# A change to a kernel

A Trainium2 kernel in raw Bass. Each change is traced through the code before it is run; then its result is given, and at the end why.

## The inputs

The reference program's inputs, by name, type and shape:

~~~text
x: float32 [8, 112, 256]
ctx_512: float32 [8, 375, 128]
mask_BxSxS_ik0: int32 [8, 112, 112]
mask_Bx1xS2_if1: int32 [8, 1, 375]
L0_xattn_Wq: float32 [256, 256]
L0_xattn_bq: float32 [256]
L0_xattn_Wk: float32 [128, 256]
L0_xattn_bk: float32 [256]
L0_xattn_Wv: float32 [128, 256]
L0_xattn_bv: float32 [256]
L0_xattn_Wo: float32 [256, 256]
L0_xattn_bo: float32 [256]
L1_xattn_Wq: float32 [256, 256]
L1_xattn_bq: float32 [256]
L1_xattn_Wk: float32 [128, 256]
L1_xattn_bk: float32 [256]
L1_xattn_Wv: float32 [128, 256]
L1_xattn_bv: float32 [256]
L1_xattn_gamma: float32 [256]
L1_xattn_beta: float32 [256]
L2_xattn_Wq: float32 [256, 256]
L2_xattn_bq: float32 [256]
L2_xattn_Wk: float32 [128, 256]
L2_xattn_bk: float32 [256]
L2_xattn_Wv: float32 [128, 256]
L2_xattn_bv: float32 [256]
L2_xattn_Wo: float32 [256, 256]
L2_xattn_bo: float32 [256]
L3_xattn_norm_g: float32 [256]
L3_xattn_norm_b: float32 [256]
L3_xattn_sa_kv: float32 [6, 256, 2048]
L3_xattn_sa_q: float32 [6, 256, 1024]
L3_xattn_sa_ow: float32 [6, 1024, 256]
L3_xattn_sa_ob: float32 [6, 256]
L3_xattn_ca_kv: float32 [6, 128, 2048]
L3_xattn_ca_q: float32 [6, 256, 1024]
L3_xattn_ca_ow: float32 [6, 1024, 256]
L3_xattn_ca_ob: float32 [6, 256]
L3_xattn_ff_w1: float32 [6, 256, 1024]
L3_xattn_ff_b1: float32 [6, 1024]
L3_xattn_ff_w2: float32 [6, 1024, 256]
L3_xattn_ff_b2: float32 [6, 256]
L3_xattn_pre_g: float32 [6, 256]
L3_xattn_pre_b: float32 [6, 256]
~~~

## The kernel

This version passes the check below. Parts that the changes do not touch are left out, as marked.

~~~python
import concourse.bass as bass
from concourse import mybir
from contextlib import ExitStack
def attention_layers(nc, x, ctx_nat, ctx_tr, self_mask, ctx_mask, front, dec, out):
    f32, f32r, i32 = mybir.dt.float32, mybir.dt.float32r, mybir.dt.int32
    ALU, ACT, AX = mybir.AluOpType, mybir.ActivationFunctionType, mybir.AxisListType
    ds = bass.ds
    B, S, E = x.shape
    _, S2, C = ctx_nat.shape
    L, _, HDIM = dec["sa_q"].shape
    P = 128
    EK = E // P
    D = 64
    H = HDIM // D
    HC = HDIM // P
    FC = dec["ff_w1"].shape[2] // P
    NB = 2
    PAIRS = B // NB
# ... lines 19 to 21 left out
    G = 4
# ... lines 23 to 25 left out
    V2 = HDIM // 512
# ... lines 27 to 30 left out
    NU = PAIRS
    assert B == NU * NB and NU % 2 == 0
    FRONT_TR = ("proj0", "sum0")
    IN_PARTS = [(l, name) for l in range(L) for name in ("sa_v", "sa_q", "sa_k")]
    LAYER_ROUNDS = EK * len(IN_PARTS) // L
    ITERATION_ROUNDS = 2
    FRONT = {"proj0": 14 * NU - 3 * NU // 2, "proj1": 14 * NU, "score0": 3 * NU, "score1": 3 * NU, "tr0": 2 * NU,
             "tr1": 2 * NU, "sum0": 3 * NU + 3 * NU // 2, "sum1": 3 * NU, "stats": NU, "tn": NU, "resid": 2 * NU, "negmax": 3 * NB * NU,
             "exp": 3 * NB * NU, "prob": 3 * NB * NU, "rtotal": 0, "turned": 0, "dve": (4 * NB + 2) * NU, "pool": NU, "high": 0, "tn_high": 0, "norm": 0}
    SELF_MASKED = -1.0e30
# ... lines 41 to 46 stand in the diff
    CV_FILLS = HALF // 2
    CA_OUT = Q_END + CV_FILLS
    FF_OUT = CA_OUT + 1 + FC // 2
    PROBS = 6
    ROWS = H * S
    TB = ROWS // P
    NT = NB * TB
    HALVES = 4
    HT = NT // HALVES
# ... lines 56 to 64 left out
    KEY_STEPS = {t: c for c, t in enumerate((1, 2, 3, 4, 6, 7, 9, 10))}
    QUERY_STEPS = {t: c for c, t in enumerate((14, 16, 17, 19, 21, 23, NT, NT + 2))}
    SUM_STEPS = {HT * m + t: (m, i) for m in range(HALVES - 1) for i, t in enumerate((11, 13, 15))}
    SUM_STEPS.update({NT + 4 + i: (HALVES - 1, i) for i in range(PIECES)})
    TAKE_STEPS = {HT * m + 16: m for m in range(HALVES - 2)}
    SCORE_0 = NT + 1
    END = NT + 4 + PIECES
    SUM_Q = 2
    SUM_BANKS = ("sum0", "sum1", "tr0", "tr1")
    BEFORE_SUMS = {"sum0": 1 + HALF, "sum1": 1 + HALF, "tr0": QC_FILLS, "tr1": QC_FILLS}
    MAIN = {"proj0": V2 + QC_FILLS + HC + CV_FILLS + 1 + FC // 2 + 1, "proj1": FF_OUT + 1, "score0": (SG + NT) // 2,
# ... lines 76 to 82 left out
    FRONT_LOOP, START, MAIN_LOOP = range(3)
    class Place:
        def __init__(self, part, it=0):
            self.part, self.it, self.n = part, it, {}
            self.self_0 = NT if part == 2 else 0
            self.tr_0 = QC_FILLS + HALVES if part == 2 else 0
        def base(self, name):
            if self.part == FRONT_LOOP:
                return 0
            if self.part == START:
                return FRONT[name]
            return FRONT[name] + BETWEEN.get(name, 0) + self.it * MAIN[name]
        def at(self, name, k):
            return self.base(name) + k
        def emptied(self, name, k):
            return self.base(name) + k + 1
        def next(self, name):
            self.n[name] = self.n.get(name, 0) + 1
            return self.n[name] - 1
        def check(self):
            want = (FRONT, BETWEEN, MAIN)[self.part]
            for name, n in self.n.items():
                assert n == want[name], (name, n, want[name])
# ... lines 106 to 114 left out
    with scope:
# ... lines 116 to 126 left out
        t_all = sb("t_all", [S, B, E])
# ... lines 128 to 215 left out
        banks = {n: scope.enter_context(nc.psum_tensor(n, [P, 512], f32))
                 for n in ("proj0", "proj1", "score0", "score1", "tr0", "tr1", "sum0", "sum1")}
        ready = {n: sem(f"{n}_ready") for n in banks}
        taken = {n: sem(f"{n}_taken") for n in banks if "score" not in n}
# ... lines 220 to 229 left out
        smask_used = sem("smask_used")
        cbias_written = sem("cbias_written")
        loaded = {n: sem(f"{n}_loaded") for n in
# ... lines 233 to 251 left out
        tn_high_ready = sem("tn_high_ready")
        tn_low_ready = sem("tn_low_ready")
# ... lines 254 to 263 left out
        def _(sp):
            def load_pair_x(u):
                sp.dma_start(ftw[u][:, :, :], x[ds(u * NB, NB)].rearrange("b s e -> s b e")).then_inc(x_loaded, 16)
            def load_pair_fmask(u):
                sp.dma_start(fcmask[u], ctx_mask[ds(u * NB, NB)].partition_broadcast(P)).then_inc(fmask_loaded, 16)
            def load_pair_ctx4(p):
                whole = KB - 1
                for g in range(GROUPS):
# ... lines 272 to 275 left out
                    sp.dma_start(ctx4[g * R:g * R + KEYS[whole], :, whole, :],
                                 ctx_nat[ds(p * NB, NB), whole * R:S2].rearrange("b k c -> k b c")).then_inc(ctx_loaded, 16)
# ... lines 278 to 280 left out
            def load_pair_smask(p):
                sp.dma_start(smask[:, :, :], self_mask[ds(p * NB, NB)].rearrange("b q k -> q b k")).then_inc(smask_loaded, 16)
            def load_pair_cmask(p):
                sp.dma_start(cmask[:, :, :], ctx_mask[ds(p * NB, NB)].partition_broadcast(P)).then_inc(cmask_loaded, 16)
# ... lines 285 to 287 left out
            def load_first(o, which, name):
                sp.dma_start(o, chunks(whole_of[which], 0)).then_inc(loaded[name], 16)
            def load_raw(r):
# ... lines 291 to 295 left out
                sp.dma_start(stage[:, 1, :], whole_of[which][l, k * P:(k + 1) * P, :]).then_inc(loaded["stage"], 16)
# ... lines 297 to 299 left out
            def load_w_o(l):
                sp.dma_start(w_o[:, :, :], chunks(dec["sa_ow"], l)).then_inc(loaded["w_o"], 16)
            def load_ca(l):
                sp.dma_start(c_kT[:, :, :], chunks(dec["ca_kT"], l)).then_inc(loaded["c_kT"], 16)
                sp.dma_start(c_v[:, :], dec["ca_kv"][ds(l, 1), :, HDIM:2 * HDIM].rearrange("o c n -> c (o n)"))\
                    .then_inc(loaded["c_v"], 16)
            def load_c_q_o(l):
                sp.dma_start(c_q[:, :, :], chunks(dec["ca_q"], l)).then_inc(loaded["c_q"], 16)
                sp.dma_start(c_o[:, :, :], chunks(dec["ca_ow"], l)).then_inc(loaded["c_o"], 16)
            def load_ff(l):
                sp.dma_start(f_1[:, :, :], chunks(dec["ff_w1"], l)).then_inc(loaded["f_1"], 16)
                sp.dma_start(f_2[:, :, :], chunks(dec["ff_w2"], l)).then_inc(loaded["f_2"], 16)
            def load_small(l):
                sp.dma_start(f_b1[:, :], dec["ff_b1"][ds(l, 1)].rearrange("o p k -> p (o k)")).then_inc(loaded["small"], 16)
                for n, name in enumerate(("pre_g", "pre_b")):
                    sp.dma_start(pre[:, n, :], dec[name][ds(l, 1)].rearrange("o p k -> p (o k)"))\
                        .then_inc(loaded["small"], 16)
                sp.dma_start(o_bias[:, 2, :], dec["ff_b2"][ds(l, 1)].partition_broadcast(S)).then_inc(loaded["small"], 16)
            def load_out_bias(n, name, l):
                sp.dma_start(o_bias[:, n, :], dec[name][ds(l, 1)].partition_broadcast(S)).then_inc(loaded[name], 16)
# ... lines 320 to 342 left out
            load_pair_smask(0)
            for u in range(NU):
                load_pair_fmask(u)
            load_first(w_vq[:, 1, :, :], "sa_q", "first_w_q")
# ... lines 347 to 357 left out
            load_first(stage[:, :, :], "sa_k", "first_w_k")
            sp.wait_ge(taken["proj1"], Place(START).emptied("proj1", 0))
# ... lines 360 to 363 left out
            sp.wait_ge(ready["proj1"], Place(START).at("proj1", HC))
            load_raw(LAYER_ROUNDS)
            for it in range(L * PAIRS):
                at = Place(MAIN_LOOP, it)
                l, p = it // PAIRS, it % PAIRS
# ... lines 369 to 376 stand in the diff
                    sp.wait_ge(ready["proj1"], at.at("proj1", SA_OUT + 1))
                    load_w_o(l + 1)
# ... lines 379 to 382 left out
                    sp.wait_ge(resid_ready, at.at("resid", 2))
                    load_out_bias(1, "ca_ob", l + 1)
# ... lines 385 to 393 stand in the diff
                load_pair_ctx4(next_p)
                if new_layer:
                    load_ca(l + 1)
# ... lines 397 to 403 stand in the diff
        def _(pool):
            pool.memset(ident[:, :], 0.0).then_inc(setup_ids, 1)
# ... lines 406 to 428 left out
            def parts_of_weights(r):
                pool.wait_ge(loaded["stage"], 16 * (r + 1))
# ... lines 431 to 434 left out
            def load_parts(it, which, name):
                l = min(it // PAIRS, L - 1)
                pool.wait_ge(parts_stored, 16 * LAYER_ROUNDS * (l + 1))
                o = w_kf_parts if which == "sa_k" else w_vq_parts
                pool.dma_start(o[:, :, :, :], stored_parts[l, which]).then_inc(loaded[name], 16)
            at = Place(FRONT_LOOP)
            for u in range(NU):
                name = FRONT_TR[u % 2]
                pool.wait_ge(ready[name], at.at(name, u // 2 + 1))
# ... lines 444 to 448 left out
            for u in range(NU):
                name = FRONT_TR[u % 2]
                before = {"proj0": 9 * NU - NU, "sum0": 2 * NU + NU}[name]
                pool.wait_ge(ready[name], at.at(name, before + u // 2 + 1))
# ... lines 453 to 460 left out
            def normalise_group(at, g):
                k = at.self_0 + g
                pr = prob[0:S, k % PROBS, :].rearrange("p (h k) -> p h k", h=G)
                pool.wait_ge(rtotal_ready, at.at("rtotal", k + 1))
                pool.tensor_tensor(pr, pr, rtotal[0:S, G * g:G * g + G].unsqueeze(2).broadcast_to([S, G, S]), ALU.mult)\
                    .then_inc(prob_ready, 1)
            at = Place(START)
            for i in range(2 * NB):
                inverse_deviation(at)
            for g in range(SG):
                normalise_group(at, g)
                if g == 2:
                    pool.wait_ge(ready["proj1"], at.at("proj1", HC + V2))
                    load_parts(0, "sa_v", "w_v")
            at.check()
            for l in range(L):
                for p in range(PAIRS):
                    it = l * PAIRS + p
                    at = Place(MAIN_LOOP, it)
                    rounds = rounds_in(it)
                    pool.wait_ge(loaded["sa_ob"], (l + 1) * 16)
# ... lines 482 to 488 stand in the diff
                    pool.wait_ge(pool_step, at.at("pool", at.next("pool") + 1))
# ... lines 490 to 495 left out
                        inverse_deviation(at)
# ... lines 497 to 504 stand in the diff
                        row = prob[:, i % PROBS, 0:S2]
                        pool.wait_ge(rtotal_ready, at.at("rtotal", i + 1))
                        pool.tensor_tensor(row, row, rtotal[:, G * SG + i:G * SG + i + 1].broadcast_to([P, S2]),
                                           ALU.mult).then_inc(prob_ready, 1)
# ... lines 509 to 522 stand in the diff
                        inverse_deviation(at)
                    normalise_group(at, 7)
                    at.check()
        @block.tensor
        def _(pe):
            def fill(at, name):
                if name in taken:
                    pe.wait_ge(taken[name], at.emptied(name, at.next(name)))
                return banks[name]
            def done(ins, name):
                ins.then_inc(ready[name], 1)
            def transposes_of(at, a, name="proj0"):
# ... lines 535 to 545 left out
            def out_rows(at, stationary, weights, written=0, slots=("proj1",), between=None):
                counts = dict(at.n)
                for b in range(NB):
                    if between and b == 1:
                        between()
# ... lines 551 to 555 left out
                    for k, (a, w) in enumerate(terms):
                        if written and b == 0:
                            name, fills = f"proj{k // written % 2}", len(terms) // 2 // written
                            pe.wait_ge(taken[name], at.emptied(name, counts[name] - fills + k // written // 2 + 1))
# ... lines 560 to 565 left out
            for n in range(3):
                before = at.n.get("proj1", 0)
                pe.wait_ge(front_loaded[n], 16 * FRONT_DMAS[n])
                for u in range(NU):
                    if n == 1:
                        pe.wait_ge(taken["proj1"], at.emptied("proj1", before - NU + u + 1))
# ... lines 572 to 576 left out
                def front_query(u):
                    name = FRONT_TR[u % 2]
                    pe.wait_ge(taken[name], at.emptied(name, turned_to[name] + u // 2 + 1))
# ... lines 580 to 587 left out
                def front_scores(u):
                    for b in range(NB):
                        for name in start:
                            pe.wait_ge(taken[name], at.emptied(name, start[name] + (1 + NB) * u + 2 + b))
# ... lines 592 to 631 left out
                for u in range(NU):
                    for b in range(NB):
                        if n != 1:
                            pe.wait_ge(taken[f"tr{b}"], at.emptied(f"tr{b}", before.get(f"tr{b}", 0) + u + 1))
# ... lines 636 to 639 left out
                for u in range(NU):
                    for b in range(NB):
                        pe.wait_ge(taken[f"sum{b}"], at.emptied(f"sum{b}", before.get(f"sum{b}", 0) + u + 1))
# ... lines 643 to 654 left out
                if n != 1:
                    for u in range(NU):
                        pe.wait_ge(taken["proj0"], at.emptied("proj0", before["proj0"] + u + 1))
                        out_rows(at, [faT[u][:, e, :] for e in range(EK)], [fwo[n][:, e, :] for e in range(EK)])
            at.check()
            pe.wait_ge(taken["proj1"], Place(START).emptied("proj1", 0))
# ... lines 661 to 677 left out
            def emptied(at, *names):
                for name in names:
                    pe.wait_ge(taken[name], at.emptied(name, at.n[name]))
            def values(at, banks_of_values, tokens=(tnT_next_high, tnT_next_high, tnT_next_low),
                       weights_of=[w_vq_parts[:, n, :, :] for n in (0, 1, 0)]):
                for i in banks_of_values:
                    b, n = i // V2, i % V2
                    col = n * 512
                    project(at, f"proj{n % 2}", [a[:, k, b * S:(b + 1) * S] for a in tokens for k in range(EK)],
                            [w[:, k, col:col + 512] for w in weights_of for k in range(EK)])
            OUT_SLOTS = ("sum1", "proj1")
            def self_scores(at, duo):
                b, c = heads_of(duo)
                pe.wait_ge(negmax_ready, at.at("negmax", at.self_0 + 2 * duo))
                for n in range(G):
                    for h in range(2):
                        rows = slice(h * D, (h + 1) * D)
                        ins = pe.matmul(banks[f"score{h}"][0:S, n * S:(n + 1) * S], qT[rows, c + n, b * S:(b + 1) * S],
                                        kT[rows, c + n, b * S:(b + 1) * S], start=True, stop=True)
                        if n == G - 1:
                            done(ins, f"score{h}")
            def self_transposes(at, g):
                k = at.self_0 + g
                pe.wait_ge(prob_ready, at.at("prob", k + 1))
                bank = fill(at, f"tr{g % 2}")
                for h in range(G):
                    ins = pe.transpose(bank[0:S, h * S:(h + 1) * S], prob[0:S, k % PROBS, h * S:(h + 1) * S],
                                       ident[0:S, 0:S])
                done(ins, f"tr{g % 2}")
            def self_sums(at, duo):
                b, c = heads_of(duo)
                for h in range(2):
                    pe.wait_ge(taken[f"tr{h}"], at.emptied(f"tr{h}", at.tr_0 + duo + 1))
                bank = fill(at, f"sum{duo % 2}")
                for n in range(G):
                    for h in range(2):
                        col = (2 * (c + n) + h) * D
                        ins = pe.matmul(bank[h * D:(h + 1) * D, n * S:(n + 1) * S], v[:, b, col:col + D],
                                        probT[0:S, h, duo % 2, n * S:(n + 1) * S], start=True, stop=True)
                done(ins, f"sum{duo % 2}")
# ... lines 718 to 720 left out
            pe.wait_ge(loaded["first_w_q"], 16)
            chunked(at, w_vq[:, 1, :, :], tnT_next, range(G))
            pe.wait_ge(loaded["first_w_k"], 16)
            chunked(at, stage, tnT_next, range(G))
            emptied(at, "proj0", "proj1")
            self_scores(at, 0)
            chunked(at, w_vq[:, 1, :, :], tnT_next, range(G, HC))
            chunked(at, stage, tnT_next, range(G, HC))
            emptied(at, "proj0", "proj1")
            self_scores(at, 1)
            pe.wait_ge(loaded["first_w_v"], 16)
            values(at, range(NB * V2), (tnT_next,), (w_vq[:, 0, :, :],))
# ... lines 733 to 740 left out
            normed(at, 1, "proj0", tn_next)
# ... lines 742 to 747 left out
            at.check()
            for l in range(L):
                for p in range(PAIRS):
                    it = l * PAIRS + p
                    next_layer = min(l + (p + 1) // PAIRS, L - 1)
# ... lines 753 to 770 stand in the diff
                    for n in range(0, HC + 4, 2):
                        if n < HC:
# ... lines 773 to 775 left out
                        if 0 <= c < HC:
                            for h in range(2):
                                pe.wait_ge(taken[f"sum{h}"], at.emptied(f"sum{h}", (SUM_Q + c) // 2 + 1))
# ... lines 779 to 788 left out
                    pe.wait_ge(ctx_loaded, 16 * PAIRS + (it + 1) * (16 * CTX_DMAS))
                    pe.wait_ge(split_ready, it + 1)
                    for t in range(END):
                        if t < NT:
                            b, tile = t // TB, slice(t % TB * P, (t % TB + 1) * P)
                            if b == 0:
                                before, last = (t * P - 1) // S // G, ((t + 1) * P - 1) // S // G
                                if t == 0 or last > before:
                                    for name in QC_SETS[last % 2]:
                                        pe.wait_ge(taken[name], at.emptied(name, fills[name] - QC_FILLS + last // 2 + 1))
                            if t < 2:
                                pe.wait_ge(negmax_ready, at.base("negmax"))
                            else:
# ... lines 802 to 813 stand in the diff
                            projected_in_parts(at, f"proj{c % 2}", w_vq_parts, tnT_next_high, tnT_next_low, c)
                        if t in SUM_STEPS:
# ... lines 816 to 819 left out
                            for j in range(piece * (KB // PIECES), (piece + 1) * (KB // PIECES)):
                                for g, (name, bank) in enumerate(zip(SUM_BANKS, sum_banks)):
                                    keys_of = slice(g * R, g * R + KEYS[j])
                                    ins = pe.matmul(bank[:, 0:HT * R], ctx4[keys_of, m // (HALVES // NB), j, :],
                                                    pT[keys_of, m % 2, :, j * R:(j + 1) * R],
# ... lines 825 to 831 stand in the diff
                    weights("c_v")
                    for c in range(HC):
                        if c % (HC // 2) == 0:
                            m = HALVES // NB + c // (HC // 2)
                            for name in SUM_BANKS:
                                pe.wait_ge(taken[name], at.emptied(name, BEFORE_SUMS[name] + m + 1))
# ... lines 838 to 840 left out
                        for n in range(2):
                            h = 2 * c + n
                            ins = pe.matmul(bank[n * D:(n + 1) * D, c % 2 * T2:(c % 2 + 1) * T2], c_v[:, h * D:(h + 1) * D],
# ... lines 844 to 866 stand in the diff
                        for g in range(4, 8):
                            self_transposes(at, g)
                            if g == 5:
# ... lines 870 to 878 stand in the diff
                act.wait_ge(ready[name], at.at(name, at.next(name) + 1))
                return banks[name]
# ... lines 881 to 890 left out
            at = Place(FRONT_LOOP)
            for n in range(3):
                def front_query(u):
                    bank = filled(at, "proj0")
                    plus(fqT[u][:, 0, :], bank[:, 0:T2], fcol[:, n, 0, 0:1]).then_inc(taken["proj0"], 1)
                def front_keys(u):
                    for b in range(NB):
                        bank = filled(at, "proj0")
                        plus(fkT[u][:, b, 0, :], bank[:, 0:S2], fcol[:, n, 1, 0:1]).then_inc(taken["proj0"], 1)
# ... lines 900 to 926 left out
                if n != 1:
                    for u in range(NU):
                        bank = filled(at, "tr0")
                        copy(probT[:, 0, :, u * S:(u + 1) * S], bank[0:KR, 0:KJ * S].rearrange("p (j s) -> p j s", j=KJ))\
                            .then_inc(taken["tr0"], 1)
# ... lines 932 to 934 left out
                if n != 1:
                    for u in range(NU):
                        bank = filled(at, "proj0")
                        plus(faT[u][:, 0, :], bank[:, 0:T2], fcol[:, n, 2, 0:1]).then_inc(taken["proj0"], 1)
            def normed(at, o, scale_bias, name, to_parts=False):
# ... lines 940 to 945 left out
                if to_parts:
                    act.wait_ge(tn_full_ready, EK * at.at("tn_high", at.next("tn_high") + 1))
# ... lines 948 to 950 left out
            def self_exponentials(at, g, heads=range(G)):
                k = at.self_0 + g
                if heads[0] == 0:
                    act.wait_ge(negmax_ready, at.at("negmax", k + 1))
                for h in heads:
                    col = G * g + h
                    row = prob[0:S, k % PROBS, h * S:(h + 1) * S]
                    ins = act.activation(row, row, ACT.Exp, bias=negmax[0:S, col:col + 1], scale=-1.0,
                                         accum_out=total[0:S, col:col + 1])
                if heads[-1] == G - 1:
                    ins.then_inc(exp_ready, 1)
            def chunk(at, o, n, func=ACT.Copy, **kw):
                bank = filled(at, "proj0")
                act.activation(o, bank[0:o.shape[0], 0:n], func, **kw).then_inc(taken["proj0"], 1)
            def values(at, b):
                chunk(at, v[:, b, 0:512], 512)
            def queries(at, c):
                chunk(at, qT[:, c, :], T2)
            def keys(at, c):
                chunk(at, kT[:, c, :], T2)
            def self_probabilities(at, g):
                bank = filled(at, "tr0")
                copy(probT[0:S, 0, g // 2 % 2, :], bank[0:S, 0:G * S]).then_inc(taken["tr0"], 1)
            def attended(at, duo):
                b, c = heads_of(duo)
                bank = filled(at, "sum0")
                copy(oT[:, c:c + G, b * S:(b + 1) * S], bank[:, 0:G * S].rearrange("p (n s) -> p n s", n=G))\
                    .then_inc(taken["sum0"], 1)
            at = Place(START)
            act.wait_ge(rows_loaded, 16 * ROW_DMAS)
            normed(at, tnT_next[:, :, :], norm, "proj0")
            for half in (0, G):
                for c in range(half, half + G, 2):
                    queries(at, c)
# ... lines 985 to 987 left out
            values(at, 0)
            self_exponentials(at, 1)
            values(at, 1)
# ... lines 991 to 994 left out
            attended(at, 0)
# ... lines 996 to 999 left out
            normed(at, tnT_next_full, norm, "proj0", True)
            self_probabilities(at, 4)
            attended(at, 2)
            self_probabilities(at, 6)
# ... lines 1004 to 1016 stand in the diff
                    for n in range(0, HC + 2, 2):
                        if n < HC:
                            bank = filled(at, "sum0")
                            copy(qcaT[:, n, :], bank[:, 0:T2]).then_inc(taken["sum0"], 1)
# ... lines 1021 to 1027 stand in the diff
                            bank = filled(at, name)
                            copy(context_rows(m, g), bank[:, 0:HT * R].rearrange("p (t q) -> p t q", q=R)).then_inc(taken[name], 1)
# ... lines 1030 to 1063 stand in the diff
                    self_probabilities(at, 6)
                    attended(at, 2)
                    assert at.n["proj0"] == MAIN["proj0"] and at.n["tr0"] == MAIN["tr0"] and at.n["sum0"] == MAIN["sum0"]
        @block.vector
        def _(dve):
            def filled(at, name):
                dve.wait_ge(ready[name], at.at(name, at.next(name) + 1))
# ... lines 1071 to 1113 left out
            for n in range(3):
# ... lines 1115 to 1174 left out
                if n != 1:
                    for u in range(NU):
                        bank = filled(at, "tr1")
                        dve.tensor_copy(probT[:, 1, :, u * S:(u + 1) * S],
                                        bank[0:KR, 0:KJ * S].rearrange("p (j s) -> p j s", j=KJ)).then_inc(taken["tr1"], 1)
# ... lines 1180 to 1192 left out
                for u in range(NU):
# ... lines 1194 to 1199 left out
                    if n == 2 and u == 0:
                        dve.wait_ge(taken["proj1"], at.emptied("proj1", at.n["proj1"]))
# ... lines 1202 to 1204 left out
                    if n == 1:
                        dve.wait_ge(taken["proj1"], at.emptied("proj1", at.n["proj1"]))
# ... lines 1207 to 1211 left out
            dve.wait_ge(taken["proj1"], Place(START).emptied("proj1", 0))
            def parts_of_normed(at, full, high, low):
# ... lines 1214 to 1217 left out
                ins.then_inc(tn_high_ready, 1)
                gate(tn_high_ready, done)
                dve.tensor_tensor(low[:, :, :], full[:, :, :], high[:, :, :].bitcast(f32), ALU.subtract).then_inc(tn_low_ready, 1)
            def chunk(at, o, n):
                bank = filled(at, "proj1")
                dve.tensor_copy(o, bank[0:o.shape[0], 0:n]).then_inc(taken["proj1"], 1)
            def values(at, b):
                chunk(at, v[:, b, 512:1024], 512)
            def new_smask(it):
                dve.wait_ge(smask_loaded, (it + 1) * 16)
                dve.tensor_scalar(sbias[:, :, :], smask[:, :, :], 0.0, SELF_MASKED, ALU.is_equal, ALU.mult)\
                    .then_inc(smask_used, 1)
                gate(smask_used, it + 1)
            def self_reciprocals(at, g):
                cols = slice(G * g, G * g + G)
                dve.wait_ge(exp_ready, at.at("exp", at.self_0 + g + 1))
                dve.reciprocal(rtotal[0:S, cols], total[0:S, cols]).then_inc(rtotal_ready, 1)
            def queries(at, c):
                chunk(at, qT[:, c, :], T2)
            def keys(at, c):
                chunk(at, kT[:, c, :], T2)
            def self_maxima(at, g):
                k = at.self_0 + g
                name = f"score{k % 2}"
                if g >= PROBS:
                    gate(ready[f"tr{g % 2}"], at.at(f"tr{g % 2}", at.tr_0 + (g - PROBS) // 2 + 1))
                gate(ready[name], at.at(name, k // 2 + 1))
                for h in range(G):
                    col = G * g + h
                    ins = dve.tensor_tensor_reduce(out=prob[0:S, k % PROBS, h * S:(h + 1) * S],
                                                   in0=banks[name][0:S, h * S:(h + 1) * S], in1=sbias[:, g // GB, :],
                                                   scale=-SCALE, scalar=3.4e38, op0=ALU.add, op1=ALU.min,
                                                   accum_out=negmax[0:S, col:col + 1])
                ins.then_inc(negmax_ready, 1)
            def self_probabilities(at, g):
                bank = filled(at, "tr1")
                dve.tensor_copy(probT[0:S, 1, g // 2 % 2, :], bank[0:S, 0:G * S]).then_inc(taken["tr1"], 1)
            def attended(at, duo):
                b, c = heads_of(duo)
                bank = filled(at, "sum1")
                dve.tensor_copy(oT[:, c:c + G, b * S:(b + 1) * S], bank[:, 0:G * S].rearrange("p (n s) -> p n s", n=G))\
                    .then_inc(taken["sum1"], 1)
# ... lines 1260 to 1271 left out
            second = t_all[:, NB:2 * NB, :]
# ... lines 1273 to 1277 left out
            values(at, 0)
            self_reciprocals(at, 1)
            values(at, 1)
# ... lines 1281 to 1290 left out
            attended(at, 1)
# ... lines 1292 to 1296 left out
            attended(at, 3)
            at.check()
# ... lines 1299 to 1305 stand in the diff
                        for b, name in enumerate(("sum1", "proj1")):
                            if between and b == 1:
                                between()
                            bank = filled(at, name)
                            dve.tensor_tensor(o[:, b, :], bank[0:S, 0:E], tw[:, b, :], ALU.add).then_inc(taken[name], 1)
                            if with_statistics:
                                dve.wait_ge(taken[name], at.emptied(name, at.n[name]))
                                averages(at, dve.bn_stats(stats[:, b, :], o[:, b, :]), (b,))
                                if b == 0 and not between:
                                    normed(at, o, batches=(0,))
                    dve.wait_ge(cmask_loaded, (it + 1) * 16)
                    dve.tensor_scalar(cbias[:, :, :], cmask[:, :, :], 0.0, MASKED, ALU.is_equal, ALU.mult)\
                        .then_inc(cbias_written, 1)
# ... lines 1319 to 1327 stand in the diff
                        dve.wait_ge(high_ready, at.at("high", c + 1))
                        dve.tensor_tensor(heads(qc_low, first), banks[name][:, 0:2 * T2].rearrange("p (n b s) -> p n b s", n=2, b=NB),
                                          heads(qc_high, first).bitcast(f32), ALU.subtract).then_inc(taken[name], 1)
                    for n in range(1, HC + 3, 2):
                        if n < HC:
                            bank = filled(at, "sum1")
                            dve.tensor_copy(qcaT[:, n, :], bank[:, 0:T2]).then_inc(taken["sum1"], 1)
# ... lines 1335 to 1341 stand in the diff
                            bank = filled(at, name)
                            dve.tensor_copy(context_rows(m, g), bank[:, 0:HT * R].rearrange("p (t q) -> p t q", q=R))\
                                .then_inc(taken[name], 1)
                    for t in range(NT + TURN_LAG):
                        if t < NT:
                            name = f"score{t % 2}"
                            col = G * SG + t
                            gate(ready[name], at.at(name, t // 2 + 1))
# ... lines 1350 to 1353 left out
                        if t < 2:
                            lower_part(HC - 2 + t)
                        if 0 <= t - 1 < NT:
# ... lines 1357 to 1359 left out
                        if 0 <= t - TURN_LAG < NT:
                            i = t - TURN_LAG
                            m = i // HT
                            if i % HT == 0 and m >= 2:
                                for name in SUM_BANKS:
# ... lines 1365 to 1401 stand in the diff
                    hidden(3)
                    self_reciprocals(at, 5)
                    self_maxima(at, 6)
                    hidden(5)
                    self_maxima(at, 7)
                    hidden(7)
# ... lines 1408 to 1415 left out
                    residual(t_all[:, ds(p * NB, NB), :], False, between=probabilities_of_last)
                    attended(at, 3)
                    assert all(at.n[k] == MAIN[k] for k in ("proj1", "tr1", "sum1", "dve", "resid"))
_DECODER = ["sa_kv", "sa_q", "sa_ow", "sa_ob", "ca_kv", "ca_q", "ca_ow", "ca_ob", "ff_w1", "ff_b1", "ff_w2", "ff_b2",
# ... lines 1420 to 1451 left out
~~~

## The check

Each version is built for the chip and then run in the instruction-level simulator with its race detector on. The run must end, and the outputs must be finite and agree with the reference within bounds. A version can fail by a data race, a semaphore race, a deadlock, NaN or inf, wrong values, a read of memory that it has not written, or a refusal by the build. The simulator fills memory that was never written with NaN and refuses most reads of bytes that still belong to an earlier tile.

## Change 1, to the kernel above

~~~diff
--- before.py
+++ after.py
@@ -41,6 +41,8 @@
     HALF = HC // 2
     SA_OUT = 0
     QC = {"proj0": V2, "proj1": 1 + V2, "tr0": 0, "tr1": 0}
+    QC_LAST = {"proj0": 0, "proj1": 1, "tr0": 0, "tr1": 0}
+    LAST = L * PAIRS - 1
     QC_SETS = (("proj0", "proj1"), ("tr0", "tr1"))
     QC_FILLS = HALF // 2
     Q_END = 1 + V2 + QC_FILLS + HC
@@ -369,8 +371,9 @@
                 next_p = (p + 1) % PAIRS
                 new_layer = p == PAIRS - 1 and l < L - 1
                 rounds = rounds_in(it)
-                sp.wait_ge(smask_used, it + 1)
-                load_pair_smask(next_p)
+                if it < LAST:
+                    sp.wait_ge(smask_used, it + 1)
+                    load_pair_smask(next_p)
                 if new_layer:
                     sp.wait_ge(resid_ready, at.at("resid", 1))
                     load_out_bias(0, "sa_ob", l + 1)
@@ -385,9 +388,9 @@
                 for r in rounds[1:2]:
                     store_parts(r)
                     load_raw(r + 1)
-                sp.wait_ge(ready["proj1"], at.at("proj1", 1 + V2 + QC_FILLS + HC // 2))
+                sp.wait_ge(ready["proj1"], at.at("proj1", 1 if it == LAST else 1 + V2 + QC_FILLS + HC // 2))
                 load_ff(l)
-                if it == L * PAIRS - 1:
+                if it == LAST:
                     break
                 sp.wait_ge(ready["proj1"], at.at("proj1", CA_OUT + 1))
                 load_pair_cmask(next_p)
@@ -397,7 +400,7 @@
                     load_c_q_o(l + 1)
                     sp.wait_ge(taken["proj1"], at.emptied("proj1", FF_OUT + 1))
                     load_small(l + 1)
-            sp.wait_ge(taken["proj1"], Place(MAIN_LOOP, L * PAIRS).emptied("proj1", 0))
+            sp.wait_ge(taken["proj1"], Place(MAIN_LOOP, LAST).emptied("proj1", FF_OUT + 1 - V2 - HC))
             sp.dma_start(out.rearrange("b s e -> s b e"), t_all[:, :, :]).then_inc(stored, 16)
             sp.wait_ge(stored, 16)
         @block.gpsimd
@@ -482,7 +485,8 @@
                     pool.wait_ge(taken["proj1"], at.emptied("proj1", 0))
                     pool.tensor_tensor(tw[:, :, :], t_all[:, ds(p * NB, NB), :],
                                        o_bias[:, 0, :].unsqueeze(1).broadcast_to([S, NB, E]), ALU.add).then_inc(resid_ready, 1)
-                    load_parts(it + 1, "sa_k", "w_k")
+                    if it < LAST:
+                        load_parts(it + 1, "sa_k", "w_k")
                     pool.wait_ge(ctx_masked, PAIRS)
                     whole = ctxT[:, ds(p * (NB * S2), NB * S2)].rearrange("p (b s) -> p b s", b=NB)
                     pool.tensor_copy(ctx_parts[:, 0, :, 0:S2], whole).then_inc(pool_step, 1)
@@ -497,8 +501,9 @@
                     pool.wait_ge(tn_ready, at.at("tn", NB))
                     pool.wait_ge(loaded["ca_ob"], (l + 1) * 16)
                     add_bias(o_bias[:, 1, :])
-                    pool.wait_ge(ready["proj1"], at.at("proj1", SA_OUT + 1 + V2))
-                    load_parts(it + 1, "sa_q", "w_q")
+                    if it < LAST:
+                        pool.wait_ge(ready["proj1"], at.at("proj1", SA_OUT + 1 + V2))
+                        load_parts(it + 1, "sa_q", "w_q")
                     for r in rounds[1:2]:
                         parts_of_weights(r)
                     for i in range(NT):
@@ -509,14 +514,18 @@
                     if it < L * PAIRS - 1:
                         pool.wait_ge(ready["proj1"], at.at("proj1", Q_END))
                         load_parts(it + 2, "sa_v", "w_v")
-                    for g in range(3):
-                        normalise_group(at, g)
+                    if it < LAST:
+                        for g in range(3):
+                            normalise_group(at, g)
                     inverse_deviation(at)
-                    normalise_group(at, 3)
+                    if it < LAST:
+                        normalise_group(at, 3)
                     inverse_deviation(at)
                     pool.wait_ge(tn_ready, at.at("tn", 2 * NB))
                     pool.wait_ge(loaded["small"], (l + 1) * (16 * SMALL))
                     add_bias(o_bias[:, 2, :])
+                    if it == LAST:
+                        break
                     for g in range(4, 7):
                         normalise_group(at, g)
                     for i in range(NB):
@@ -753,18 +762,22 @@
                     at = Place(MAIN_LOOP, it)
                     def weights(name):
                         pe.wait_ge(loaded[name], (l + 1) * 16)
+                    final = it == LAST
                     pe.wait_ge(taken["proj0"], at.emptied("proj0", 0))
-                    pe.wait_ge(tn_high_ready, at.at("tn_high", 0))
-                    pe.wait_ge(tn_low_ready, at.at("tn_high", 0))
-                    pe.wait_ge(loaded["w_v"], (it + 1) * 16)
-                    values(at, (0,))
+                    if not final:
+                        pe.wait_ge(tn_high_ready, at.at("tn_high", 0))
+                        pe.wait_ge(tn_low_ready, at.at("tn_high", 0))
+                        pe.wait_ge(loaded["w_v"], (it + 1) * 16)
+                        values(at, (0,))
                     for i in range(2):
                         pe.wait_ge(taken[f"sum{i}"], at.emptied(f"sum{i}", 0))
                     weights("w_o")
                     out_rows(at, [oT[:, c, :] for c in range(HC)], [w_o[:, c, :] for c in range(HC)], slots=OUT_SLOTS)
-                    values(at, (2, 1))
+                    if not final:
+                        values(at, (2, 1))
                     normed(at, 0, "sum0")
-                    values(at, (3,))
+                    if not final:
+                        values(at, (3,))
                     weights("c_q")
                     emptied(at, "sum0")
                     weights("c_kT")
@@ -802,12 +815,12 @@
                                 pe.wait_ge(negmax_ready, at.at("negmax", t - 1))
                             high, low = (a[:, b, tile] for a in (qc_high, qc_low))
                             project(at, f"score{t % 2}", [high, high, low], [ctx_parts[:, n, b, :] for n in (0, 1, 0)])
-                        if t in KEY_STEPS:
+                        if t in KEY_STEPS and not final:
                             c = KEY_STEPS[t]
                             if c == 0:
                                 pe.wait_ge(loaded["w_k"], (it + 1) * 16)
                             projected_in_parts(at, f"proj{c % 2}", w_kf_parts, tnT_next_high, tnT_next_low, c)
-                        if t in QUERY_STEPS:
+                        if t in QUERY_STEPS and not final:
                             c = QUERY_STEPS[t]
                             if c == 0:
                                 pe.wait_ge(loaded["w_q"], (it + 1) * 16)
@@ -825,7 +838,7 @@
                                                     start=j == 0, stop=j == KB - 1)
                                     if j == KB - 1:
                                         done(ins, name)
-                        if t == SCORE_0:
+                        if t == SCORE_0 and not final:
                             for i in range(2):
                                 pe.wait_ge(taken[f"proj{i}"], at.emptied(f"proj{i}", at.n[f"proj{i}"] - 1 + i))
                             self_scores(at, 0)
@@ -844,23 +857,28 @@
                                             cT[:, :, h * S:(h + 1) * S], start=True, stop=True)
                         if c % 2 == 1:
                             done(ins, name)
-                    self_scores(at, 1)
+                    if not final:
+                        self_scores(at, 1)
                     weights("c_o")
                     out_rows(at, [oT[:, c, :] for c in range(HC)], [c_o[:, c, :] for c in range(HC)], written=2,
                              slots=OUT_SLOTS)
-                    self_transposes(at, 0)
-                    self_transposes(at, 1)
-                    self_scores(at, 2)
+                    if not final:
+                        self_transposes(at, 0)
+                        self_transposes(at, 1)
+                        self_scores(at, 2)
                     normed(at, 1, "proj0")
-                    self_sums(at, 0)
-                    self_transposes(at, 2)
-                    self_transposes(at, 3)
+                    if not final:
+                        self_sums(at, 0)
+                        self_transposes(at, 2)
+                        self_transposes(at, 3)
                     pe.wait_ge(loaded["f_1"], (it + 1) * 16)
                     emptied(at, "proj0")
                     chunked(at, f_1, tnT, (0, 1))
-                    self_sums(at, 1)
+                    if not final:
+                        self_sums(at, 1)
                     chunked(at, f_1, tnT, (2, 3))
-                    self_scores(at, 3)
+                    if not final:
+                        self_scores(at, 3)
                     chunked(at, f_1, tnT, range(4, FC))
                     pe.wait_ge(loaded["f_2"], (it + 1) * 16)
                     def between():
@@ -870,9 +888,10 @@
                                 normed(at, 2, "proj0", tn_next)
                         self_sums(at, 2)
                     out_rows(at, [hT[:, c, :] for c in range(FC)], [f_2[:, c, :] for c in range(FC)], written=1,
-                             slots=OUT_SLOTS, between=between)
-                    self_sums(at, 3)
-                    at.check()
+                             slots=OUT_SLOTS, between=None if final else between)
+                    if not final:
+                        self_sums(at, 3)
+                        at.check()
         @block.scalar
         def _(act):
             def filled(at, name):
@@ -1004,13 +1023,15 @@
             at.check()
             for l in range(L):
                 for p in range(PAIRS):
-                    at = Place(MAIN_LOOP, l * PAIRS + p)
-                    values(at, 0)
-                    values(at, 1)
+                    it = l * PAIRS + p
+                    at, final = Place(MAIN_LOOP, it), it == LAST
+                    if not final:
+                        values(at, 0)
+                        values(at, 1)
                     normed(at, tnT, norm, "sum0")
                     def upper_part(c):
                         name = QC_SETS[c // 2 % 2][c % 2]
-                        act.wait_ge(ready[name], at.at(name, QC[name] + c // 4 + 1))
+                        act.wait_ge(ready[name], at.at(name, (QC_LAST if final else QC)[name] + c // 4 + 1))
                         first = c // 2 * G + c % 2
                         copy(heads(qc_high, first), banks[name][:, 0:2 * T2].rearrange("p (n b s) -> p n b s", n=2, b=NB))\
                             .then_inc(high_ready, 1)
@@ -1021,7 +1042,7 @@
                         if n >= 2:
                             upper_part(n - 2)
                             upper_part(n - 1)
-                    at.n["proj0"] += QC_FILLS
+                    at.n["proj0"] = at.n.get("proj0", 0) + QC_FILLS
                     at.n["tr0"] = QC_FILLS
                     def contexts(m):
                         for g, name in ((0, "sum0"), (2, "tr0")):
@@ -1030,34 +1051,43 @@
                     for t in range(NT):
                         row = prob[:, t % PROBS, 0:S2]
                         softmax_row(at, t, row, row, -1.0, G * SG + t)
-                        if KEY_STEPS.get(t, 1) % 2 == 0:
+                        if KEY_STEPS.get(t, 1) % 2 == 0 and not final:
                             keys(at, KEY_STEPS[t])
-                        if QUERY_STEPS.get(t, 1) % 2 == 0:
+                        if QUERY_STEPS.get(t, 1) % 2 == 0 and not final:
                             queries(at, QUERY_STEPS[t])
                         if t in TAKE_STEPS:
                             contexts(TAKE_STEPS[t])
-                    queries(at, HC - 2)
+                    if not final:
+                        queries(at, HC - 2)
                     contexts(2)
-                    self_exponentials(at, 0)
+                    if not final:
+                        self_exponentials(at, 0)
                     contexts(3)
                     chunk(at, oT[:, 0:2, :].rearrange("p c t -> p (c t)"), 2 * T2)
-                    self_exponentials(at, 1)
+                    if not final:
+                        self_exponentials(at, 1)
                     chunk(at, oT[:, 4:6, :].rearrange("p c t -> p (c t)"), 2 * T2)
-                    self_exponentials(at, 2)
-                    self_exponentials(at, 3)
-                    self_probabilities(at, 0)
+                    if not final:
+                        self_exponentials(at, 2)
+                        self_exponentials(at, 3)
+                        self_probabilities(at, 0)
                     act.wait_ge(loaded["small"], (l + 1) * (16 * SMALL))
                     normed(at, tnT, pre, "proj0")
-                    attended(at, 0)
-                    self_probabilities(at, 2)
+                    if not final:
+                        attended(at, 0)
+                        self_probabilities(at, 2)
                     for c in range(0, FC, 2):
-                        if c < FC // 2:
+                        if c < FC // 2 and not final:
                             self_exponentials(at, 4, range(c, c + 2))
                         chunk(at, hT[:, c, :], T2, ACT.Relu, bias=f_b1[:, c:c + 1])
+                        if final:
+                            continue
                         if c < FC // 2:
                             self_exponentials(at, 5, range(c, c + 2))
                         else:
                             self_exponentials(at, 6, range(c - FC // 2, c - FC // 2 + 2))
+                    if final:
+                        break
                     self_exponentials(at, 7)
                     self_probabilities(at, 4)
                     normed(at, tnT_next_full, norm, "proj0", True)
@@ -1299,7 +1329,7 @@
             for l in range(L):
                 for p in range(PAIRS):
                     it = l * PAIRS + p
-                    at = Place(MAIN_LOOP, it)
+                    at, final = Place(MAIN_LOOP, it), it == LAST
                     next_tokens = t_all[:, ds((p + 2) % PAIRS * NB, NB), :]
                     def residual(o, with_statistics=True, between=None):
                         dve.wait_ge(resid_ready, at.at("resid", at.next("resid") + 1))
@@ -1319,9 +1349,10 @@
                     gate(cbias_written, it + 1)
                     residual(tw)
                     normed(at, tw, batches=(1,))
-                    values(at, 0)
-                    values(at, 1)
-                    new_smask(it + 1)
+                    if not final:
+                        values(at, 0)
+                        values(at, 1)
+                        new_smask(it + 1)
                     def lower_part(c):
                         name = QC_SETS[c // 2 % 2][c % 2]
                         first = c // 2 * G + c % 2
@@ -1335,7 +1366,7 @@
                         if 3 <= n < HC:
                             lower_part(n - 3)
                             lower_part(n - 2)
-                    at.n["proj1"] += QC_FILLS
+                    at.n["proj1"] = at.n.get("proj1", 0) + QC_FILLS
                     at.n["tr1"] = QC_FILLS
                     def contexts(m):
                         for g, name in ((1, "sum1"), (3, "tr1")):
@@ -1365,37 +1396,48 @@
                                     gate(ready[name], at.at(name, BEFORE_SUMS[name] + m - 1))
                             dve.wait_ge(prob_ready, at.at("prob", i + 1))
                             dve.transpose(pT[:, m % 2, i % HT, :], prob[:, i % PROBS, 0:S2B]).then_inc(turned, 1)
-                        if KEY_STEPS.get(t, 0) % 2 == 1:
+                        if KEY_STEPS.get(t, 0) % 2 == 1 and not final:
                             keys(at, KEY_STEPS[t])
-                        if t < NT and QUERY_STEPS.get(t, 0) % 2 == 1:
+                        if t < NT and QUERY_STEPS.get(t, 0) % 2 == 1 and not final:
                             queries(at, QUERY_STEPS[t])
                         if t in TAKE_STEPS:
                             contexts(TAKE_STEPS[t])
                     contexts(2)
-                    self_maxima(at, 0)
-                    self_maxima(at, 1)
-                    queries(at, HC - 1)
-                    self_reciprocals(at, 0)
+                    if not final:
+                        self_maxima(at, 0)
+                        self_maxima(at, 1)
+                        queries(at, HC - 1)
+                        self_reciprocals(at, 0)
                     contexts(3)
                     chunk(at, oT[:, 2:4, :].rearrange("p c t -> p (c t)"), 2 * T2)
-                    self_reciprocals(at, 1)
+                    if not final:
+                        self_reciprocals(at, 1)
                     chunk(at, oT[:, 6:8, :].rearrange("p c t -> p (c t)"), 2 * T2)
-                    self_maxima(at, 2)
-                    self_maxima(at, 3)
-                    self_reciprocals(at, 2)
+                    if not final:
+                        self_maxima(at, 2)
+                        self_maxima(at, 3)
+                        self_reciprocals(at, 2)
                     def last_reciprocals_and_first_normed():
-                        self_reciprocals(at, 3)
+                        if not final:
+                            self_reciprocals(at, 3)
                         normed(at, tw, batches=(0,))
                     residual(tw, between=last_reciprocals_and_first_normed)
-                    self_probabilities(at, 1)
+                    if not final:
+                        self_probabilities(at, 1)
                     normed(at, tw, batches=(1,))
-                    self_maxima(at, 4)
-                    self_probabilities(at, 3)
-                    self_maxima(at, 5)
+                    if not final:
+                        self_maxima(at, 4)
+                        self_probabilities(at, 3)
+                        self_maxima(at, 5)
                     def hidden(c):
                         bank = filled(at, "proj1")
                         dve.tensor_scalar(hT[:, c, :], bank[:, 0:T2], f_b1[:, c:c + 1], 0.0, ALU.add, ALU.max)\
                             .then_inc(taken["proj1"], 1)
+                    if final:
+                        for c in range(1, FC, 2):
+                            hidden(c)
+                        residual(t_all[:, ds(p * NB, NB), :], False)
+                        break
                     hidden(1)
                     self_reciprocals(at, 4)
                     attended(at, 1)
~~~

### Trace

1. Hunks in order.
 - Constants: `QC_LAST` gives QC bank indices without values; `LAST = L * PAIRS - 1`.
 - SP: smask reload skipped at LAST; `load_ff` waits proj1 count 1 there; the output store waits a smaller proj1 taken count.
 - Pool: w_k and w_q loads (w_kf_parts, w_vq_parts), `normalise_group` calls on prob and the loop's tail skipped at LAST.
 - PE: values, keys, queries, self scores, transposes, sums and `between` skipped; banks proj, score, tr, sum.
 - ACT: the matching evacuations and exponentials skipped; QC index switched; `break` after hT.
 - DVE: the matching evacuations, `new_smask`, maxima and reciprocals skipped; a separate tail of `hidden` and the last residual.

2. Sizes and count convention. `values` uses columns 512:1024, so HDIM=1024, HC=8, V2=2, HALF=4, QC_FILLS=2, CV_FILLS=2. Q_END=1+2+2+8=13, CA_OUT=15, FF_OUT=16+FC/2. `fill` waits taken >= base+k+1 for fill k, so taken starts one ahead; `filled` waits ready >= base+k+1. After fill k is emptied, taken is base+k+2.

3. proj1 fills on PE at LAST: SA output 0; the QC fills 1 and 2; no keys or queries; CV 3 and 4; CA output 5; hidden 6 to 5+FC/2; FF output 6+FC/2. DVE: the first residual leaves n=1, `at.n.get("proj1", 0) + QC_FILLS` gives 3, the two chunks take 3 and 4, the second residual 5, `hidden` for odd c takes 6 onwards, the last residual 6+FC/2. The counts agree. The self-wait `at.emptied(name, at.n[name])` in the second residual is base+7, which equals one initial plus six takes, two of them from `lower_part`.

4. proj0 at LAST: QC 0 and 1, CV 2 and 3, `normed(at, 1, "proj0")` 4, hidden from 5. ACT has no proj0 key before QC; `at.n.get("proj0", 0) + QC_FILLS` gives 2 without a KeyError. Chunks take 2 and 3, normed 4, hT even c from 5. PE's `emptied(at, "proj0")` is then base+6, met once ACT has taken fill 4. Agreed.

5. Does `upper_part` read the right fill? With QC_LAST, c=0 waits proj0 base+1, c=4 base+2; c=1 waits proj1 base+2 (fill 1, after SA output), c=5 base+3. For tr0 and tr1 both tables hold 0. `lower_part` waits only high_ready, which follows ACT's read, and then increments taken. PE's wait before the context scores uses `fills[name] - QC_FILLS + last // 2 + 1`, relative to the counts. The line that forms `fills` is left out; the expression is relative and has no V2 in it. Closed on the printed part.

6. Could proj0's taken now be raised by two engines without order? It is raised by ACT in LAST-1, then by DVE for QC, then by ACT for CV. Each raise needs a ready from PE, and PE's `fill` waits the previous raise. PE also keeps `pe.wait_ge(taken["proj0"], at.emptied("proj0", 0))`. Ordered.

7. sum and tr banks. sum0: normed 0, queries 1 to 4, contexts 5 to 8; `BEFORE_SUMS` is 1+HALF=5, unaffected. sum1: SA output 0, queries 1 to 4, contexts 5 to 8, CA output 9, FF output 10. In a normal trip `self_sums(1)` lies between the last two, with `attended(at, 1)`; both are gone, so DVE's next is 10. tr0 and tr1 start contexts at 2 on all engines. The out_rows wait with written=2 computes 4-2+0+1=3 for proj0 from the live counts, thus fills 0 to 2 taken, which covers the first CV chunk. Right.

8. Does the earlier `load_ff` overwrite live weights? The name w_kf_parts, and the old wait for HC//2 key fills, suggest f_1 and f_2 share bytes with the key parts; the allocation is left out. At LAST `load_parts(it + 1, "sa_k", "w_k")` and the key matmuls are both gone. The last readers are keys and FF matmuls of LAST-1. SP waits ready proj1 >= base+1, raised by SA output's last matmul at LAST, later on PE. The Trainium skill's TensorE page states that MATMULs start and complete in program order, so the old reads are finished. The w_k load of LAST-1 was awaited by PE before its keys. f_1 and f_2 counts reach (LAST+1)*16 since `load_ff(l)` still runs before `break`. Ordered.

9. Other loads. smask: one initial load and one per it<LAST makes L*PAIRS loads; the last `new_smask(it + 1)`, at LAST-1, waits (LAST+1)*16. Satisfied. w_v: at LAST-1 Pool still loads for it+2, whose count no `wait_ge` now asks for. Does a later access meet it? At LAST the w_q load and every printed reader of w_vq_parts are skipped, so the load is idle. Whether those bytes belong to another buffer too is left out.

10. Pool at LAST. Three resid_ready increments stay: the tensor_tensor and two `add_bias`; DVE takes resid three times. Four `inverse_deviation` calls meet the statistics of the two tw residuals; the third, `residual(t_all..., False)`, has none. tn reaches 2*NB from DVE's two pairs of `normed` batches, so `add_bias(o_bias[:, 2, :])` proceeds, and only then may the last residual read tw. The skipped wait on SA_OUT+1+V2 would be base+3, still reachable, but guarded only the w_q load; the prob normalisation keeps `pool.wait_ge(rtotal_ready, ...)`.

11. Score banks and prob. Score steps wait `at.base("negmax")` for t<2, counting all of LAST-1, which runs complete. Cross groups come first in negmax, rtotal and prob since `self_0 = NT`, so removing the self groups leaves no gap below a used count. ready score likewise: cross fills t//2 precede the self ones.

12. Removed `SCORE_0` waits on proj0 and proj1 guarded qT and kT only; the CV fills wait for themselves. DVE's `hidden` reads f_b1: ACT waits loaded["small"] before normed, PE waits that proj0 take, then fills hidden, so the read is ordered. hT's readers in out_rows (written=1) wait both proj takes, k//2+1 from counts. PE's `between=None` drops normed(2) and self_sums(2) together with their ACT and DVE partners.

13. The end. SP waits emptied("proj1", FF_OUT+1-2-8) = base+8+FC/2, and fill 6+FC/2 emptied gives base+6+FC/2+2, the same number. sum1's half of the residual is an earlier DVE instruction; the store thus depends on DVE completing in queue order, and the skill's PSUM page calls the VectorE queue strict FIFO. The old wait had the same meaning, one fill later in numbering. `break` leaves the inner loop with l=L-1, so no outer trip follows; the skipped checks and the ACT/DVE asserts would have compared full counts and are rightly not reached. PE's `at.check()` is guarded.

14. Weighing. No operand, space or shape is new. The riskiest access is the early `load_ff` over bytes that keys may share; the SP wait on proj1 base+1 closes it. The bank counts of all engines agree through LAST. What remains is in unseen lines: rounds in the last trip, the rest of the QC fill code, aliases of w_vq_parts. The forecast is a pass.

Verdict before the run: it passes the check (chance of passing: 87 in 100).

### Result

The version passed the check.

## Why change 1 passed

A near version deadlocked:

~~~text
DeadlockException: Deadlock detected!
simulate(): machine quiescent with 49 timeline(s) still parked — deadlock:
  core 0 I-159: parked on SemWait { wait: SyncWait { sync_type: semaphore, id: 101, ant_name: Some("proj1_ready"), wait_mode: sem_ge_imm, wait_value: Some(75), wait_reg: None }, receive_overhead_ns: 0 }
  core 0 I-19104: parked on SemWait { wait: SyncWait { sync_type: semaphore, id: 100, ant_name: Some("proj0_ready"), wait_mode: sem_ge_imm, wait_value: Some(68), wait_reg: None }, receive_overhead_ns: 8 }
[cut]
~~~

From that version to this one (the hunks that bear on the fault; 11 others are left out):

~~~diff
--- before.py
+++ after.py
@@ -763,7 +763,7 @@
                     def weights(name):
                         pe.wait_ge(loaded[name], (l + 1) * 16)
-                    last = it == LAST
+                    final = it == LAST
                     pe.wait_ge(taken["proj0"], at.emptied("proj0", 0))
-                    if not last:
+                    if not final:
                         pe.wait_ge(tn_high_ready, at.at("tn_high", 0))
                         pe.wait_ge(tn_low_ready, at.at("tn_high", 0))
@@ -816,10 +816,10 @@
                             high, low = (a[:, b, tile] for a in (qc_high, qc_low))
                             project(at, f"score{t % 2}", [high, high, low], [ctx_parts[:, n, b, :] for n in (0, 1, 0)])
-                        if t in KEY_STEPS and not last:
+                        if t in KEY_STEPS and not final:
                             c = KEY_STEPS[t]
                             if c == 0:
                                 pe.wait_ge(loaded["w_k"], (it + 1) * 16)
                             projected_in_parts(at, f"proj{c % 2}", w_kf_parts, tnT_next_high, tnT_next_low, c)
-                        if t in QUERY_STEPS and not last:
+                        if t in QUERY_STEPS and not final:
                             c = QUERY_STEPS[t]
                             if c == 0:
@@ -839,5 +839,5 @@
                                     if j == KB - 1:
                                         done(ins, name)
-                        if t == SCORE_0 and not last:
+                        if t == SCORE_0 and not final:
                             for i in range(2):
                                 pe.wait_ge(taken[f"proj{i}"], at.emptied(f"proj{i}", at.n[f"proj{i}"] - 1 + i))
@@ -858,15 +858,15 @@
                         if c % 2 == 1:
                             done(ins, name)
-                    if not last:
+                    if not final:
                         self_scores(at, 1)
                     weights("c_o")
                     out_rows(at, [oT[:, c, :] for c in range(HC)], [c_o[:, c, :] for c in range(HC)], written=2,
                              slots=OUT_SLOTS)
-                    if not last:
+                    if not final:
                         self_transposes(at, 0)
                         self_transposes(at, 1)
                         self_scores(at, 2)
                     normed(at, 1, "proj0")
-                    if not last:
+                    if not final:
                         self_sums(at, 0)
                         self_transposes(at, 2)
@@ -875,8 +875,8 @@
                     emptied(at, "proj0")
                     chunked(at, f_1, tnT, (0, 1))
-                    if not last:
+                    if not final:
                         self_sums(at, 1)
                     chunked(at, f_1, tnT, (2, 3))
-                    if not last:
+                    if not final:
                         self_scores(at, 3)
                     chunked(at, f_1, tnT, range(4, FC))
@@ -889,6 +889,6 @@
                         self_sums(at, 2)
                     out_rows(at, [hT[:, c, :] for c in range(FC)], [f_2[:, c, :] for c in range(FC)], written=1,
-                             slots=OUT_SLOTS, between=None if last else between)
-                    if not last:
+                             slots=OUT_SLOTS, between=None if final else between)
+                    if not final:
                         self_sums(at, 3)
                         at.check()
~~~

The easiest place to break is the PE flag. It is set once per trip and tested again after the context-score loop, so its name must survive that loop. The loop contains `before, last = (t * P - 1) // S // G, ((t + 1) * P - 1) // S // G`. This version's `final = it == LAST` is not touched by it.

The near version wrote `last = it == LAST`. While `b == 0` the loop rebinds that name; it is nonzero, hence true, from the first step whose tile ends past the first G heads, and at the last such step it is (H-1)//G = 15//4 = 3. From that first nonzero step on, `not last` is false in every trip, so PE skips the remaining keys, the queries, and the self scores, transposes and sums. ACT and DVE print no such rebinding and go on waiting for those fills. The message shows parked waits on `proj1_ready` (75) and `proj0_ready` (68), counts that PE's fills never reached. It names no engine. PE's `at.check()`, guarded by the same flag, was skipped too and could not object. In the unchanged kernel the assignment is harmless, because no flag had that name.

With the flag intact, the counts also match: PE, ACT and DVE drop the same fills, `QC_LAST` shifts the bank indices, and SP's final wait is lowered by V2 + HC. The deciding rule, that a Python assignment replaces the flag, comes from the code; no skill page is needed.

On a chip. No chip run of this version is shown, and a pass in the simulator leaves that open.

The trace in hindsight. The forecast was right. Steps 3, 4 and 7 decided it by matching proj and sum counts on all engines, and step 13 matched SP's closing wait. No step asked whether the PE flag keeps its value through `before, last = ...`, although step 5 studied the wait beside it.

Step 13 is false in "one fill later in numbering": the old threshold is base+FF_OUT+2, the new one base+FF_OUT-8, ten apart (V2 + HC).

Step 5 rested on the unseen formation of `fills`, step 8 guessed that f_1 and f_2 share bytes with the key parts, step 9 left aliases of w_vq_parts open, and step 10's count of four `inverse_deviation` calls rests on a left-out loop. The pass settles these for the simulated run only.

To carry over. When a change adds a flag at the top of a long unrolled body and tests it again further down, search the body for assignments to that name, then check that each engine drops the same fills.
